# A change to a kernel

A Trainium2 kernel in raw Bass for eight cores. Each change is traced through the code before it is run; then its result is given, and at the end why.

## The inputs

The reference program's inputs, by name, type and shape, before any split over the cores:

~~~text
L0_attn_x: float32 [8, 2048, 2048]
L0_attn_Wi: float32 [128, 2048]
L0_attn_Wo: float32 [2048, 128]
L0_attn_A_log: float32 [128, 16]
L0_attn_Wb: float32 [16, 128]
L0_attn_Wc: float32 [16, 128]
L0_attn_Wdt: float32 [128, 128]
L0_attn_b_dt: float32 [128]
L0_attn_Wg: float32 [128, 2048]
L0_ffn_w_norm: float32 [2048]
L0_ffn_w_gv: float32 [16384, 2048]
L0_ffn_w_out: float32 [2048, 8192]
~~~

## The kernel

This version passes the check below. Parts that the changes do not touch are left out, as marked.

~~~python
import contextlib
import numpy as np
import concourse.bass as bass
import concourse.mybir as mybir
from concourse.bass_utils import run_bass_kernel_spmd
F32 = mybir.dt.float32
BF16 = mybir.dt.bfloat16
FP8 = mybir.dt.float8e4
FP16 = mybir.dt.float16
ALU = mybir.AluOpType
AF = mybir.ActivationFunctionType
AX = mybir.AxisListType
S = 2048
D = 2048
NSC = 128
KST = 16
H = 8192
TS = 512
NTS = S // TS
DC = D // 128
HC = H // 128
NT = S // 128
HALF = S // 2
# ... lines 24 to 30 stand in the diff
        self.n = 0
        self.items = []
        self.seen = {}
    def wait(self, *tokens):
        for tok in tokens:
            if tok is None:
                continue
            h, v = tok
            if self.seen.get(id(h), 0) >= v:
                continue
            self.seen[id(h)] = v
            self.items.append((None, h, v))
    def do(self, fn, count=True):
        if count:
            self.n += 1
        self.items.append((fn, self.h if count else None, 1))
        return (self.h, self.n)
    def dma(self, slot, fn):
        slot.n += 16
        self.items.append((fn, slot.h, 16))
        return (slot.h, slot.n)
# ... lines 52 to 63 left out
def build_program():
    nc = bass.Bass("TRN2", target_bir_lowering=False)
    st = contextlib.ExitStack()
    def din(name, shape):
        return nc.dram_tensor(name, shape, F32, kind="ExternalInput").ap()
    xq = din("xq", [NTS, 4, 128, 4 * TS])
    xn = din("xn", [NT, 128, D])
# ... lines 71 to 73 left out
    wbT = din("wbT", [NSC, KST])
    wcT = din("wcT", [NSC, KST])
    woT = din("woT", [NSC, D])
    alog = din("alog", [NSC, KST])
    bdt = din("bdt", [NSC, 1])
    wnrep = din("wnrep", [128, D])
    wgvt = din("wgvt", [HC, 2, 128, DC * 128])
    woutT = din("woutT", [HC, 128, D])
    out = nc.dram_tensor("out", [NT, 128, D], F32, kind="ExternalOutput").ap()
# ... lines 83 to 89 stand in the diff
    po = Queue(st, nc, "sPOOL")
    sp = Queue(st, nc, "sSP")
    def slot(name):
        return Slot(st, nc, name)
    def sb(stack, name, shape, dt, side="left"):
        return stack.enter_context(nc.sbuf_tensor(name, shape, dt, side=side))
    def ps(stack, name, shape, dt=F32):
        return stack.enter_context(nc.psum_tensor(name, shape, dt))
    onesf = sb(st, "onesf", [128, 128], F32)
    identf = sb(st, "identf", [128, 128], F32)
    identb = sb(st, "identb", [128, 128], BF16)
    magn = sb(st, "magn", [128, 1], F32)
    magp = sb(st, "magp", [128, 1], F32)
# ... lines 103 to 105 left out
    accg = sb(st, "accg", [128, 2 * HC], F32)
    acco = sb(st, "acco", [128, 2 * HC], F32)
    red2 = sb(st, "red2", [128, 2], F32)
    wsc = sb(st, "wsc", [128, 8], F32)
    st1 = sb(st, "st1", [128, 16 * NT], F32)
    hcl = sb(st, "hcl", [128, NT], F32)
    c1c = sb(st, "c1c", [128, NT], F32)
    c2c = sb(st, "c2c", [128, NT], F32)
    SUM, SSQ, MU, MU2, VAR, SD, RS, V1, V2, SD2, RI, GM, HM, RH, SR, SUMB = range(16)
    def col(kind, i, n=1):
# ... lines 116 to 127 stand in the diff
    rcount = [-NFRONT % RING]
    def ring_load(src):
        s = rcount[0] % RING
        rcount[0] += 1
        ap = rap[s]
        sp.wait(*rfree[s])
        tok = sp.dma(rslot[s], lambda e: e.dma_start(out=ap, in_=src))
        rfree[s] = []
        return s, ap, tok
    one = [slot(f"ld{i}") for i in range(4)]
# ... lines 138 to 145 left out
    wbc_b = sb(sB, "wbc_b", [NSC, 2 * KST], BF16, "right")
    alog_s = sb(sB, "alog_s", [NSC, KST], F32, "right")
    carry = sb(sB, "carry", [NSC, KST], F32, "right")
# ... lines 149 to 151 left out
    w_s = sb(sB, "w_s", [NSC, 2 * TS], F32, "right")
    sp2 = sb(sB, "sp2", [NSC, TS], F32, "right")
    ak = sb(sB, "ak", [NSC, 3 * TS], F32, "right")
    uk = sb(sB, "uk", [NSC, 2 * TS], F32, "right")
    stk = sb(sB, "stk", [NSC, 2 * TS], F32, "right")
# ... lines 157 to 163 stand in the diff
    wnb = sb(sA, "wnb", [128, D], F32)
    pA = contextlib.ExitStack()
    pz = ps(pA, "pz", [NSC, TS])
    pg = ps(pA, "pg", [NSC, TS])
    pb = ps(pA, "pb", [NSC, TS])
    pc = ps(pA, "pc", [NSC, TS])
    py = ps(pA, "py", [NSC, TS])
    pwo = ps(pA, "pwo", [128, 2 * TS])
    ptr = ps(pA, "ptr", [128, D // 2], BF16)
    xslot = [slot(f"xn{i}") for i in range(NX)]
    def chain(*fns):
        for f in fns:
            t = dv.do(f)
            dv.wait(t)
        return t
    t_small = None
    for ap, src in ((wdt_f[:], wdtT), (wbc_f[:, 0:KST], wbT), (wbc_f[:, KST:2 * KST], wcT),
                    (alog_s[:], alog), (bdt_s[:], bdt)):
# ... lines 182 to 184 left out
    po.wait(t_one)
# ... lines 186 to 188 left out
    po.wait(t_idf)
    t_idb = po.do(lambda e: e.tensor_copy(out=identb[:], in_=identf[:]))
    t_magp = dv.do(lambda e: e.memset(magp[:], MAGIC))
# ... lines 192 to 194 left out
    def cast_in(src, out, eng=dv):
        s, ap, tok = ring_load(src)
        eng.wait(tok)
# ... lines 198 to 204 left out
    def abs_act(n=1):
        for _ in range(n):
            i = g_next[0]
            if i >= len(g_tiles) - 2:
                return
            g_next[0] += 1
            s, ap, tok = ring_load(wgvt[g_tiles[i]])
            ac.wait(tok)
            t_absa[0] = ac.do(lambda e, ap=ap, i=i: e.activation(out=ap, in_=ap, func=AF.Abs,
                                                     accum_out=accg[:, i:i + 1]))
            rfree[s].append(t_absa[0])
    def abs_dve(n=1, keep=False):
        for _ in range(n):
# ... lines 218 to 221 left out
            s, ap, tok = ring_load(wgvt[g_tiles[i]])
            dv.wait(tok)
# ... lines 224 to 229 left out
    t_cast, t_zg, t_zb, t_gs, t_dtm, t_dt, t_w, t_sp = {}, {}, {}, {}, {}, {}, {}, {}
# ... lines 231 to 236 left out
    def zg_mm(q, c):
        pe.wait(t_cast[(q, c)], t_wib, t_wgb)
        if c == 0:
            pe.wait(t_w.get(q - 1), t_dt.get(q - 1))
# ... lines 241 to 246 left out
    def zg_out(q):
        ac.wait(t_zg[q], t_pcl.get(q - 2))
        t_zb[q] = ac.do(lambda e: e.copy(out=half(zbf, q), in_=pz[:]))
        ac.wait(t_ybf.get(q - 2))
# ... lines 251 to 253 left out
    def softplus(q):
        d = half(dt_s, q)
        ac.wait(t_dtm[q], t_small, t_akl.get(q - 2))
        ac.do(lambda e: e.activation(out=d, in_=pg[:], func=AF.Relu, bias=bdt_s[:]))
        ac.wait(t_dt.get(q - 1))
# ... lines 259 to 267 left out
    def dt_w(q):
# ... lines 269 to 271 left out
        dv.wait(t_dt[q], t_uk.get(16 * q - 17))
        t_w[q] = dv.do(lambda e: e.tensor_mul(out=half(w_s, q), in0=d, in1=pz[:]))
    NSTEP = 4 * KST
    t_ak, t_uk, t_st, t_p, t_pb, t_pc, t_y = {}, {}, {}, {}, {}, {}, {}
# ... lines 276 to 278 left out
    def emit_ak(t):
        q, k = divmod(t, KST)
        po.wait(t_na[0], t_dt[q], t_st.get(t - 3))
# ... lines 282 to 286 left out
    def emit_bc(t, dst, c, kept, after):
        q, k = divmod(t, KST)
        pe.wait(t_wbc, t_zb[q], after)
# ... lines 290 to 294 left out
    def emit_uk(t):
        q = t // KST
        dv.wait(t_pb[t], t_w[q])
        t_uk[t] = dv.do(lambda e: e.tensor_mul(out=half(uk, t), in0=half(w_s, q), in1=pb[:]))
    def scan_dve(t):
        q, k = divmod(t, KST)
        dv.wait(t_ak[t], t_uk[t], t_cy.get(t - KST), t_car)
# ... lines 302 to 306 left out
        dv.wait(t_st[t], t_pc[t], t_y.get(t - 2))
# ... lines 308 to 310 left out
    def scan_pe(t):
        q, k = divmod(t, KST)
        if t + 2 < NSTEP:
            emit_bc(t + 2, pb, 0, t_pb, t_uk[t + 1])
        if t + 1 < NSTEP:
            emit_bc(t + 1, pc, KST, t_pc, t_p[t])
        pe.wait(t_p[t], t_idf)
        if k == 0:
            pe.wait(t_ybf.get(q - 1))
        t_y[t] = pe.do(lambda e: e.matmul(py[:], identf[:], half(pk, t), start=(k == 0),
                                          stop=(k == KST - 1)))
    def y_out(q):
        dv.wait(t_y[16 * q + 15], t_gs[q], t_ysp.get(q - 1))
# ... lines 324 to 329 stand in the diff
    t_rt, t_stat, t_scl = {}, {}, {}
    t_xn, t_s1, t_sq, t_g, t_gm, t_t, t_qb, t_tr, t_ev, t_wol = {}, {}, {}, {}, {}, {}, {}, {}, {}, {}
    def rs(i):
        return res[:, (i % NX) * D:(i % NX + 1) * D]
    def qbi(i):
        return qb[:, (i % 2) * D:(i % 2 + 1) * D]
    def xload(i):
        if i < NT:
            ac.wait(t_qb.get(i - NX))
            t_xn[i] = ac.dma(xslot[i % NX], lambda e: e.dma_start(out=rs(i), in_=xn[i]))
    def wo_mm(i, h):
        q = i // 4
        pe.wait(t_ybf[q], t_wob, t_s1.get((i, 0) if h else (i - 1, 1)))
        for c in range(2):
            t_wol[(i, h)] = pe.do(lambda e, c=c: e.matmul(
                pwo[:, c * TS:(c + 1) * TS], half(ybf, q)[:, (i % 4) * 128:(i % 4 + 1) * 128],
                wo_s[:, (2 * h + c) * TS:(2 * h + c + 1) * TS], start=True, stop=True),
                count=(c == 1))
        if i % 4 == 3 and h == 1:
            t_wol[q] = t_wol[(i, h)]
    def add_res(i, h):
        r = rs(i)[:, h * 1024:(h + 1) * 1024]
        dv.wait(t_wol[(i, h)], t_xn[i])
        t_s1[(i, h)] = dv.do(lambda e: e.scalar_tensor_tensor(
            out=r, in0=pwo[:], scalar=1.0, in1=r, op0=ALU.mult, op1=ALU.add,
            accum_out=col(SUMB if h else SUM, i)))
    def square(i):
        ac.wait(t_s1[(i, 0)], t_s1[(i, 1)], t_sq.get(i - 1))
        t_sq[i] = ac.do(lambda e: e.activation(out=sqj[:], in_=rs(i), func=AF.Square,
                                               accum_out=col(SSQ, i)))
    def root(i0, k, dst, src):
        c = lambda kind: col(kind, i0, 2)
        ac.wait(t_stat[(i0, k)], t_eps)
        t_rt[(i0, k)] = ac.do(lambda e: e.activation(out=c(dst), in_=c(src), func=AF.Sqrt,
                                                     bias=epsc[:]))
# ... lines 365 to 402 left out
    def round_act(i):
        ac.wait(t_t[i], t_mag, t_tr.get((i - 2, 1)))
        t_qb[i] = ac.do(lambda e: e.activation(out=qbi(i), in_=rs(i), func=AF.Identity,
                                               bias=magn[:]))
    def trans(i, h):
        pe.wait(t_qb[i], t_idb, t_ev.get((i, 0) if h else (i - 1, 1)))
# ... lines 409 to 510 left out
    po.wait(t_wob)
# ... lines 512 to 523 left out
    for t in range(NSTEP + 16 + 6):
        q, k = divmod(t, KST)
        if t < NSTEP:
            scan_dve(t)
            scan_pe(t)
            if q + 1 < 4:
# ... lines 530 to 534 left out
                    zg_out(q + 1)
                elif k == 11:
                    softplus(q + 1)
                elif k == 13:
# ... lines 539 to 546 stand in the diff
                y_out(q)
                wo_mm(4 * q, 0)
        elif t >= NSTEP + 8:
            abs_dve(1)
        if t == NSTEP + 3:
            dv.wait(t_ak[NSTEP - 1], t_y[NSTEP - 1], t_pc[NSTEP - 1], t_ysp[3], (dv.h, dv.n))
            sB.close()
            Ta = sb(sQ, "Ta", [128, 3 * 8 * TS], FP16, "right")
            Bop = [bops(0, Ta), None]
            tsum = bsums(0, Ta)
# ... lines 557 to 559 left out
    dv.wait(t_ev[(NT - 1, 1)], t_qb[NT - 1], t_s1[(NT - 1, 1)], t_wol[3])
    sA.close()
    Tb = sb(sQ, "Tb", [128, 3 * 8 * TS], FP16, "right")
    sA = contextlib.ExitStack()
    dg = sb(sA, "dg", [128, 2 * TS], F32)
# ... lines 565 to 567 left out
    for b in range(NTS):
# ... lines 569 to 577 left out
        pe.wait(t, t_one, t_c1[b - 2] if b >= 2 else t_uk[NSTEP - 1], t_p[NSTEP - 1])
# ... lines 579 to 590 left out
    pe.wait(t, t_one, t_s1[(NT - 1, 1)])
# ... lines 592 to 597 left out
    t_mq = chain(lambda e: e.tensor_scalar_mul(out=wsc[:, 2:3], in0=wsc[:, 0:1], scalar1=1.0 / QB),
                 lambda e: e.tensor_scalar(out=c1c[:], in0=hcl[:], scalar1=wsc[:, 2:3],
                                           scalar2=None, op0=ALU.mult))
    t_pend = [t_ev[(NT - 1, 1)], t_mq, (pe.h, pe.n), (ac.h, ac.n), t_ysp[3]]
    pA.close()
    sA.close()
    sR.close()
    sF = contextlib.ExitStack()
    Mx = sb(sF, "Mx", [128, S], F32)
    NW = 3
    wop = sb(sF, "wop", [128, NW * 7 * 1024], FP8)
    wa21 = sb(sF, "wa21", [128, 1024], FP8)
    sn = sb(sF, "sn", [128, 4 * TS], F32)
# ... lines 611 to 618 stand in the diff
    oslot = [slot(f"qs{i}") for i in range(NO)]
    hslot = [slot(f"half{i}") for i in range(NHALF)]
    hfree = [[] for _ in range(NHALF)]
    hcount = [4]
    def half_load(src):
        s = hcount[0] % NHALF
        hcount[0] += 1
        ap = ring[:, s * 1024:(s + 1) * 1024]
        sp.wait(*hfree[s])
        tok = sp.dma(hslot[s], lambda e: e.dma_start(out=ap, in_=src))
        hfree[s] = []
        return s, ap, tok
# ... lines 631 to 633 left out
    GATE, VAL = 1, 0
# ... lines 635 to 644 left out
    def tern_half(jp, h, i, src=None, eng=None):
        s, ap, tok = src or half_load(wsrc(jp, h, i))
        eng = eng or po
        eng.wait(tok, t_mq)
# ... lines 649 to 651 left out
        ac.wait(t, t_as.get("A21") if i == 2 else None, before(jp, h))
        t_A[(jp, h, i)] = ac.do(lambda e: e.activation(out=out, in_=ap, func=AF.Sign,
                                                       bias=magn[:], saturate=False))
        hfree[s].append(t_A[(jp, h, i)])
    t_as = {}
    def wsums(jp, h):
        A = lambda n: aop(jp, h, n)
        def tt(o, x, y, op):
            t_as[(jp, h, o)] = dv.do(lambda e: e.tensor_tensor(out=A(o), in0=x, in1=y, op=op,
                                                                    saturate=False))
            return t_as[(jp, h, o)]
# ... lines 663 to 667 left out
        t = tt("S2", A("S1"), A("A11"), ALU.subtract)
        dv.wait(t)
        tt("S4", A("A12"), A("S2"), ALU.subtract)
    o_abs, t_qo, t_os = {}, {}, {}
    def osrc(i):
        return woutT[i // 2][:, (i % 2) * 1024:(i % 2 + 1) * 1024]
    def abs_half(i):
        s, ap, tok = half_load(osrc(i))
        ac.wait(tok)
# ... lines 677 to 699 stand in the diff
        t = dv.do(lambda e: e.tensor_reduce(out=red2[:, 1:2], in_=acco[:], axis=AX.X, op=ALU.add))
        pe.wait(t)
        t = pe.do(lambda e: e.matmul(bank[:, 0:1], onesf[:], red2[:, 1:2], start=True, stop=True))
        dv.wait(t)
        t_so[0] = chain(lambda e: e.tensor_scalar(
            out=wsc[:, 3:4], in0=bank[:, 0:1], scalar1=1.0 / (H * D), scalar2=EPS,
            op0=ALU.mult, op1=ALU.max))
        t_rd_o[0] = t_so[0]
        t_so[0] = chain(lambda e: e.reciprocal(out=wsc[:, 4:5], in_=wsc[:, 3:4]),
# ... lines 709 to 712 left out
    CH = (("P1", PA, "A11", "B11", True), ("P7", PD, "S3", "T3", True),
# ... lines 714 to 717 left out
    t_pr, t_sn, t_x, t_y, t_e, t_u, t_us, t_ua, t_mxx = {}, {}, {}, {}, {}, {}, {}, {}, {}
# ... lines 719 to 721 left out
    def products(n, xs):
        jp, tp, h = n // 4, (n // 2) % 2, 1 - n % 2
        for x in xs:
            name, b, a, t2, first = CH[x]
            if b == PA:
                pe.wait({"P1": t_y.get(n - 2), "P6": t_sn.get((n, "p1")),
                         "P5": t_sn.get((n, "u2"))}[name])
                if name == "P1":
                    pe.wait(t_sn.get((n - 2, "u4")), t_rd_o[0])
            elif b == PD:
                pe.wait(t_red.get(0) if n == NSET - 1 else None)
                pe.wait(t_x.get(n - 2) if first else t_sn[(n, "p7")])
            else:
                pe.wait((t_x if b == PB else t_y).get(n - 2))
            pe.wait(t_A[(jp, h, A_TOK[a])] if a in A_TOK else t_as[(jp, h, a)])
            pe.wait(t_T[(tp, int(t2[1]))] if t2[0] == "T" else None)
            w, m, o = aop(jp, h, a), Bop[tp][t2], bank(h, b)
            for k in range(8):
                t_pr[(n, name)] = pe.do(lambda e, k=k, w=w, m=m, o=o, first=first: e.matmul(
                    o, w[:, k * 128:(k + 1) * 128], m[:, k * TS:(k + 1) * TS],
                    start=(first and k == 0), stop=(k == 7), skip_group_check=not first),
                    count=(k == 7))
            if n == 4 * (HC // 4) - 1 and x == 2:
                mean_o(bank(GATE, PC))
        if tp == 1 and xs[-1] == 6:
            t_setend[(jp, h)] = t_pr[(n, "P5")]
    SN = {"p1": (0, "P1", PA), "u2": (1, "P6", PA), "u4": (2, "P5", PA), "p7": (3, "P7", PD)}
    def snap(n, name):
        h = 1 - n % 2
        i, prod, b = SN[name]
        ac.wait(t_pr[(n, prod)], (t_x if i < 2 else t_y).get(n - 1))
# ... lines 753 to 760 left out
    def combine(n, v):
        h, p, snv, sgv, uv, m, q = parts(n, v)
        o = sgv if h == GATE else uv
        if v == 0:
            dv.wait(t_pr[(n, "P2")], t_pr[(n, "P4")], t_sn[(n, "p1")], t_sn[(n, "u2")])
        else:
            dv.wait(t_pr[(n, "P3")], t_pr[(n, "P5")], t_sn[(n, "p7")], t_sn[(n, "u4")])
        dv.wait(t_mxx.get((n - 1, v)) if h == GATE else t_us.get(m - NU))
# ... lines 769 to 786 left out
    def through(n, v):
# ... lines 788 to 791 left out
        else:
            jp = n // 4
            ac.wait(t_u[m])
            t_us[m] = ac.dma(uslot[m % NU], lambda e: e.dma_start(
                out=u_sp[4 * q:4 * q + 4, jp].rearrange("t p w -> p t w"),
                in_=uv.rearrange("p (t w) -> p t w", t=4)))
            t_ua[m] = ac.do(lambda e: e.activation(out=sgv, in_=uv, func=AF.Abs))
    def largest(n, v):
        h, p, snv, sgv, uv, m, q = parts(n, v)
        o = Mx[:, q * TS:(q + 1) * TS].rearrange("p (t w) -> p t w", t=4)
        a = sgv.rearrange("p (t j w) -> p j t w", j=2, t=4)
        dv.wait(t_ua[m], t_mx0, t_mxx.get((n - 4, v)))
# ... lines 804 to 821 stand in the diff
        pe.wait(*(t_mxx[(n, v)] for n in (NSET - 3 + 2 * g,) for v in (0, 1)),
                t_x[NSET - 3 + 2 * g], t_y[NSET - 3 + 2 * g])
        for i in range(8):
            t_tr2[g] = pe.do(lambda e, i=i: e.transpose(
                bank2(h, 0)[:, i * 128:(i + 1) * 128],
                Mx[:, (8 * g + i) * 128:(8 * g + i + 1) * 128], identf[:]), count=(i == 7))
        dv.wait(t_tr2[g])
        t_red[g] = dv.do(lambda e: e.tensor_reduce(
            out=hcl[:, 8 * g:8 * g + 8].rearrange("p (t w) -> p t w", w=1),
            in_=bank2(h, 0).rearrange("p (t w) -> p t w", t=8), axis=AX.X, op=ALU.max))
# ... lines 832 to 834 left out
    def stage_scales(g):
        s = slice(8 * g, 8 * g + 8)
        c = lambda kind: col(kind, 8 * g, 8)
        dv.wait(t_red[g])
        t_sc[g] = chain(
            lambda e: e.tensor_mul(out=c2c[:, s], in0=hcl[:, s], in1=c1c[:, s]),
            lambda e: e.tensor_scalar_max(out=c2c[:, s], in0=c2c[:, s], scalar1=EPS),
            lambda e: e.reciprocal(out=hcl[:, s], in_=c2c[:, s]),
            lambda e: e.scalar_tensor_tensor(out=hcl[:, s], in0=hcl[:, s], scalar=QB,
                                             in1=c1c[:, s], op0=ALU.mult, op1=ALU.mult),
            lambda e: e.tensor_scalar(out=c2c[:, s], in0=c2c[:, s], scalar1=wsc[:, 5:6],
                                      scalar2=None, op0=ALU.mult),
            lambda e: e.tensor_scalar_mul(out=c(V1), in0=c(RS), scalar1=2.0),
            lambda e: e.scalar_tensor_tensor(out=c(V2), in0=c(MU), scalar=-1.0, in1=c(V1),
                                             op0=ALU.mult, op1=ALU.mult),
# ... lines 850 to 860 stand in the diff
            pe.wait(t_dgs[(g, k)], t_red[g], t_x[NSET - 2 + g], t_y[NSET - 2 + g])
            o = bank2(h, 2 - 2 * k)
# ... lines 863 to 869 stand in the diff
                    out=s2b[:, 2 * g * TS:2 * (g + 1) * TS], in_=o))
            else:
# ... lines 872 to 966 stand in the diff
                  dv if i % 2 == 0 else po)
    wsums(0, GATE)
    NSET = 2 * HC
    n_o = [0, 0]
    def job(n, i):
        jp, s = divmod(n, 4)
        if s in (0, 2) or jp == HC // 2 - 1:
            if jp < HC // 4:
# ... lines 975 to 981 left out
    for n in range(NSET):
# ... lines 983 to 1013 left out
        snap(n, "u2")
        if n == 0:
            tern_half(0, VAL, 3)
            t_mx0 = po.do(lambda e: e.memset(Mx[:], 0.0))
            wsums(0, VAL)
        if n == 0:
            job(n, 0)
        job(n, 1)
        job(n, 2)
        job(n, 3)
# ... lines 1024 to 1095 stand in the diff
    blk = st.enter_context(nc.Block())
    blk.tensor(pe.emit)
    blk.vector(dv.emit)
    blk.scalar(ac.emit)
    blk.gpsimd(po.emit)
    blk.sync(sp.emit)
# ... lines 1102 to 1133 left out
~~~

## The check

Each version is built for the chip and then run in the instruction-level simulator with its race detector on. The run must end, and the outputs must be finite and agree with the reference within bounds. A version can fail by a data race, a semaphore race, a deadlock, NaN or inf, wrong values, a read of memory that it has not written, or a refusal by the build. The simulator fills memory that was never written with NaN and refuses most reads of bytes that still belong to an earlier tile. The race detector takes semaphore waits and drains, with what follows from them, as order. Queue order serves between TensorE's matmuls and transposes, except in the row-tile case below; on another engine it does not order a compute instruction's write after an earlier compute instruction's read, whatever the distance. It also counts as data races, when nothing orders them, two engines on one PSUM bank and 32-partition quadrant, reads included; two matmuls from different row tiles of one tiling mode into one bank and quadrant; and two Pool instructions in which different Q7 cores both read or both write the same 16 partitions, the cores being counted from each operand's start partition. A wait on an engine's compute instruction covers its earlier compute instructions. Most reads of SBUF or PSUM bytes last written under another tensor's name are refused, padding included.

## Change 1, to the kernel above

~~~diff
--- before.py
+++ after.py
@@ -24,7 +24,7 @@
 EPS = 1e-5
 QB = 127.0
 MAGIC = 12582912.0
-RING = 5
+RING = 4
 class Queue:
     def __init__(self, stack, nc, name):
         self.h = stack.enter_context(nc.semaphore(name))
@@ -83,7 +83,8 @@
     u_sp = nc.dram_tensor("u_sp", [NT, HC // 2, 128, 256], F32, kind="Internal").ap()
     y_sp = nc.dram_tensor("y_sp", [NSC, S], F32, kind="Internal").ap()
     wo_sp = nc.dram_tensor("wo_sp", [NSC, D], BF16, kind="Internal").ap()
-    qo_sp = nc.dram_tensor("qo_sp", [HC, 128, D // 2], BF16, kind="Internal").ap()
+    wq_sp = nc.dram_tensor("wq_sp", [2, 4, 128, 8 * 7 * 256], BF16, kind="Internal").ap()
+    r_sp = nc.dram_tensor("r_sp", [NT, 128, D // 2], F32, kind="Internal").ap()
     pe = Queue(st, nc, "sPE")
     dv = Queue(st, nc, "sDVE")
     ac = Queue(st, nc, "sACT")
@@ -116,12 +117,12 @@
         return st1[:, kind * NT + i:kind * NT + i + n]
     sQ = contextlib.ExitStack()
     q1 = sb(sQ, "q1", [128, NTS * DC * TS], FP16)
-    NHALF = 5
+    NHALF = 4
     ring = sb(sQ, "ring", [128, NHALF * 1024], F32)
     sR = contextlib.ExitStack()
-    ringb = sb(sR, "ringb", [128, 3 * 2048], F32)
+    ringb = sb(sR, "ringb", [128, 2 * 2048], F32)
     rap = [ring[:, 0:2048], ring[:, 2048:4096]] + [ringb[:, i * 2048:(i + 1) * 2048]
-                                                   for i in range(3)]
+                                                   for i in range(2)]
     rslot = [slot(f"ring{i}") for i in range(RING)]
     rfree = [[] for _ in range(RING)]
     NFRONT = 2 + 16 + 1 + 2 * HC - 2
@@ -157,7 +158,7 @@
     pk = sb(sB, "pk", [NSC, 2 * TS], F32, "right")
     yf = sb(sB, "yf", [NSC, TS], F32, "right")
     ybf = sb(sA, "ybf", [NSC, 2 * TS], BF16)
-    NX = 3
+    NX = 4
     res = sb(sA, "res", [128, NX * D], F32)
     qb = sb(sA, "qb", [128, 2 * D], BF16)
     sqj = sb(sA, "sqj", [128, D], BF16)
@@ -324,6 +325,7 @@
         t_yf[q] = dv.do(lambda e: e.tensor_mul(out=yf[:], in0=py[:], in1=half(gsil, q)))
         dv.wait(t_yf[q], t_wol.get(q - 2))
         t_ybf[q] = dv.do(lambda e: e.tensor_copy(out=half(ybf, q), in_=yf[:]))
+    def y_store(q):
         po.wait(t_yf[q])
         t_ysp[q] = po.dma(one[2], lambda e: e.dma_start(
             out=y_sp[:, q * TS:(q + 1) * TS], in_=yf[:]))
@@ -539,8 +541,10 @@
                     dt_w(q + 1)
         if t + 2 < NSTEP:
             emit_ak(t + 2)
+        if t % KST == 1 and 0 < q <= 4:
+            y_store(q - 1)
+        abs_act(2 if t < NSTEP and t % 4 == 3 else 1)
         roots(t)
-        abs_act(2 if t < NSTEP and t % 4 == 3 else 1)
         tiles(t)
         if t < NSTEP:
             if k == KST - 1:
@@ -611,8 +615,8 @@
     sg = sb(sF, "sg", [128, 4 * TS], F32)
     NU = 3
     ub = sb(sF, "ub", [128, NU * 2 * TS], F32)
-    NO = 4
-    qo_t = sb(sF, "qo_t", [128, NO * 1024], FP8)
+    NO = 2
+    qo_t = sb(sF, "qo_t", [128, NO * 7 * TS], FP8)
     pF = contextlib.ExitStack()
     pvg = ps(pF, "pvg", [128, 8 * TS])
     uslot = [slot(f"us{i}") for i in range(NU)]
@@ -677,23 +681,32 @@
         o_abs[i] = ac.do(lambda e: e.activation(out=ap, in_=ap, func=AF.Abs,
                                                 accum_out=acco[:, i:i + 1]))
         hfree[s].append(o_abs[i])
-    def tern_o(i):
-        s, ap, tok = half_load(osrc(i))
+    def tern_o(k):
+        p, r = divmod(k, 2)
+        dp, j = divmod(p, HC // 2)
+        s, ap, tok = half_load(osrc(2 * (j + r * HC // 2) + dp))
         ac.wait(tok, t_so[0], t_magp)
         t = ac.do(lambda e: e.activation(out=ap, in_=ap, func=AF.Identity, scale=wsc[:, 4:5],
                                          bias=magp[:]))
-        if i >= 1:
-            store_o(i - 1)
-        ac.wait(t, t_os.get(i - NO))
-        t_qo[i] = ac.do(lambda e: e.activation(out=qo_t[:, (i % NO) * 1024:(i % NO + 1) * 1024],
-                                               in_=ap, func=AF.Sign, bias=magn[:],
-                                               saturate=False))
-        hfree[s].append(t_qo[i])
-    def store_o(i):
-        ac.wait(t_qo[i])
-        t_os[i] = ac.dma(oslot[i % NO], lambda e: e.dma_start(
-            out=qo_sp[i // 2][:, (i % 2) * 512:(i % 2 + 1) * 512],
-            in_=qo_t[:, (i % NO) * 1024:(i % NO + 1) * 1024].bitcast(BF16)))
+        ac.wait(t, t_os.get(p - NO))
+        tile = qo_t[:, (p % NO) * 7 * TS:(p % NO + 1) * 7 * TS]
+        t_qo[k] = ac.do(lambda e: e.activation(out=tile[:, r * 1024:(r + 1) * 1024], in_=ap,
+                                               func=AF.Sign, bias=magn[:], saturate=False))
+        hfree[s].append(t_qo[k])
+        if r == 1:
+            b = lambda i: tile[:, i * TS:(i + 1) * TS]
+            tt = lambda o, u, v: po.do(lambda e: e.tensor_tensor(
+                out=b(o), in0=b(u), in1=b(v), op=ALU.subtract, saturate=False))
+            po.wait(t_qo[k - 1], t_qo[k])
+            t1 = tt(4, 1, 0)
+            t3 = tt(6, 3, 1)
+            po.wait(t1)
+            t2 = tt(5, 3, 4)
+            po.wait(t2, t3)
+            po.wait(tt(1, 2, 5))
+            t_os[p] = po.dma(oslot[p % NO], lambda e: e.dma_start(
+                out=wq_sp[dp, j // 8][:, (j % 8) * 1792:(j % 8 + 1) * 1792],
+                in_=tile.bitcast(BF16)))
     t_so = [None]
     def mean_o(bank):
         dv.wait(o_abs[2 * HC - 1])
@@ -804,18 +817,28 @@
         t = dv.do(lambda e: e.tensor_max(out=o, in0=a[:, 0], in1=o))
         dv.wait(t)
         t_mxx[(n, v)] = dv.do(lambda e: e.tensor_max(out=o, in0=a[:, 1], in1=o))
+    GB = 8 * 7 * TS
     qoa = q1[:].bitcast(FP8)
+    wgr = [qoa[:, 0:GB], qoa[:, 32768:32768 + GB], None, None]
+    yr = qoa[:, GB:32768].bitcast(BF16)
+    uu = qoa[:, 32768 + GB:65536].bitcast(F32)
     s2b = c1b
-    yr, wo2 = ring[:, 3072:4096].bitcast(BF16), ring[:, 4096:5120].bitcast(BF16)
-    ta32 = Ta[:, 0:4 * D].bitcast(F32)
-    dg2 = ta32[:, D:2 * D]
-    q2c = ([Ta[:, 4 * D + k * 1024:4 * D + (k + 1) * 1024].bitcast(BF16) for k in range(4)] +
-           [Tb[:, k * 1024:(k + 1) * 1024].bitcast(BF16) for k in range(12)])
-    qslot = [slot(f"qo{i}") for i in range(16)]
-    stslot = [slot(f"ust{i}") for i in range(3)]
+    aops = [Ta[:, 0:7 * 1024], Tb[:, 0:7 * 1024]]
+    wo2 = Ta[:, 7168:8192].bitcast(BF16)
+    y32 = Ta[:, 8192:12288].bitcast(F32)
+    sqd = Tb[:, 7168:8192].bitcast(BF16)
+    lts = [None, Tb[:, 8192:12288].bitcast(F32)]
+    dg2 = [Ta[:, 0:4096].bitcast(F32), lts[1]]
+    wslot = [slot(f"wq{i}") for i in range(4)]
+    stslot = [slot(f"ust{i}") for i in range(4)]
     ltslot = [slot(f"lnt{i}") for i in range(2)]
+    rhslot = slot("rh")
     otslot = [slot(f"out{i}") for i in range(2)]
-    t_qo_in, t_ust, t_q2, t_mm2, t_lnt, t_out, t_r2, t_rd = {}, {}, {}, {}, {}, {}, {}, {}
+    ohslot = slot("outh")
+    NG = 64
+    t_row = [None]
+    t_w, t_ust, t_mul, t_add, t_A2, t_pd, t_fr = {}, {}, {}, {}, {}, {}, {}
+    t_lt, t_r, t_sq2, t_lst, t_rh, t_rst, t_wo2, t_Y = {}, {}, {}, {}, {}, {}, {}, {}
     t_red, t_tr2, t_sc, t_dgs, t_rows, t_s2b, t_yr = {}, {}, {}, {}, {}, {}, {}
     t_y0 = [None]
     def stage_max(g, h):
@@ -850,11 +873,12 @@
             lambda e: e.reciprocal(out=c(HM), in_=c2c[:, s]),
             lambda e: e.tensor_mul(out=c(HM), in0=c(HM), in1=c(V1)))
     def stage_diags(g):
-        dv.wait(t_sc[g], t_rows.get(0), t_pr[(NSET - 3, "P5")])
+        dv.wait(t_sc[g], t_rows.get(0), t_pr[(NSET - (3 if g == 0 else 1), "P5")])
+        dg = dg2[g]
         for k, ap in enumerate((hcl, col(HM, 0, NT))):
             for i in range(8):
                 t_dgs[(g, k)] = dv.do(lambda e, i=i, k=k, ap=ap: e.tensor_scalar(
-                    out=dg2[:, (8 * k + i) * 128:(8 * k + i + 1) * 128], in0=identf[:],
+                    out=dg[:, (8 * k + i) * 128:(8 * k + i + 1) * 128], in0=identf[:],
                     scalar1=ap[:, 8 * g + i:8 * g + i + 1], scalar2=None, op0=ALU.mult))
     def stage_rows(g, h):
         for k in (0, 1):
@@ -863,7 +887,7 @@
             for b in range(2):
                 t = t_rows[g] = pe.do(lambda e, b=b, o=o, k=k: e.matmul(
                     o[:, b * TS:(b + 1) * TS], onesf[:],
-                    dg2[:, (2 * k + b) * TS:(2 * k + b + 1) * TS], start=True, stop=True))
+                    dg2[0][:, (2 * k + b) * TS:(2 * k + b + 1) * TS], start=True, stop=True))
             if k == 0:
                 ac.wait(t, t_e[(NSET - 2, 0)], t_e[(NSET - 2, 1)])
                 t_s2b[g] = ac.do(lambda e, o=o: e.copy(
@@ -872,95 +896,268 @@
                 dv.wait(t, t_y0[0])
                 t_yr[g] = dv.do(lambda e, o=o: e.tensor_mul(
                     out=yr[:, 2 * g * TS:2 * (g + 1) * TS],
-                    in0=ta32[:, 2 * g * TS:2 * (g + 1) * TS], in1=o))
+                    in0=y32[:, 2 * g * TS:2 * (g + 1) * TS], in1=o))
     def first_loads():
         for f in hfree:
             sp.wait(*f)
-        sp.wait(t_pr[(NSET - 3, "P5")], *(t_os[i] for i in range(2 * HC - NO, 2 * HC)))
-        t_y0[0] = sp.dma(one[3], lambda e: e.dma_start(out=ta32[:, 0:S], in_=y_sp))
-        t_y0[0] = sp.dma(one[3], lambda e: e.dma_start(out=wo2, in_=wo_sp))
-        for b in range(4):
-            load_qo(b)
-    def load_u(i, c):
-        m = 8 * i + c
-        if m == 0:
+        sp.wait(t_pr[(NSET - 3, "P5")], *(t_os[p] for p in range(HC - NO, HC)))
+        t_y0[0] = sp.dma(one[3], lambda e: e.dma_start(out=y32, in_=y_sp))
+        load_wo2(0)
+        load_u(0)
+        load_w(0, 0)
+    def load_wo2(dp):
+        t_wo2[dp] = sp.dma(one[3], lambda e: e.dma_start(out=wo2,
+                                                         in_=wo_sp[:, dp * 1024:(dp + 1) * 1024]))
+    def load_w(dp, g):
+        for h in range(2):
+            t_w[(dp, g, h)] = sp.dma(wslot[g], lambda e, h=h: e.dma_start(
+                out=wgr[g][:, h * GB // 2:(h + 1) * GB // 2].bitcast(BF16),
+                in_=wq_sp[dp, g][:, h * GB // 4:(h + 1) * GB // 4]))
+    def split(G):
+        return G // 32, (G // 4) % 8, G % 4
+    PARTS = ((0, 0), (0, 1), (1, 0), (1, 1))
+    AOPS = {"A11": 0, "A12": 1, "A22": 2, "A21": 3, "S1": 3, "S2": 4, "S3": 5, "S4": 6}
+    USER = {"A11": "P1", "A12": "P2", "A22": "P4", "A21": "P5", "S2": "P6", "S3": "P7", "S4": "P3"}
+    def a2(G, name):
+        c = AOPS[name] * 1024
+        return aops[G % 2][:, c:c + 1024]
+    def load_u(G):
+        if G >= NG:
+            return
+        dp, v, g = split(G)
+        if G == 0:
             sp.wait(*(t_us[k] for k in range(NSET - 2 - NU, NSET - 2)))
-        sp.wait(t_q2.get(m - 3))
-        t_ust[m] = sp.dma(stslot[m % 3], lambda e: e.dma_start(
-            out=ring[:, (m % 3) * 1024:(m % 3 + 1) * 1024].rearrange("p (j w) -> p j w", j=4),
-            in_=u_sp[i, 4 * c:4 * c + 4].rearrange("j p w -> p j w")))
-    def load_qo(b):
-        if b == 4:
-            sp.wait(t_pr[(NSET - 1, "P5")])
-        o = (qoa if b < 8 else qob)[:, b % 8 * 4 * D:(b % 8 + 1) * 4 * D]
-        t_qo_in[b] = sp.dma(qslot[b], lambda e: e.dma_start(
-            out=o.bitcast(BF16).rearrange("p (j w) -> p j w", j=4),
-            in_=qo_sp[4 * b:4 * b + 4].rearrange("j p w -> p j w")))
-    def quant(i, c):
-        m = 8 * i + c
-        uc = ring[:, (m % 3) * 1024:(m % 3 + 1) * 1024]
-        u3 = uc.rearrange("p (j w) -> p j w", j=8)
-        sc = s2b[:, i * 128:(i + 1) * 128].rearrange("p (j w) -> p j w", j=1).broadcast_to(
-            (128, 8, 128))
-        dv.wait(t_ust[m], t_s2b[i // 8])
-        t = dv.do(lambda e: e.tensor_tensor(out=u3, in0=u3, in1=sc, op=ALU.mult))
-        dv.wait(t, t_mm2.get(i - 2), t_pr[(NSET - (3 if m < 4 else 1), "P5")])
-        t_q2[m] = dv.do(lambda e: e.tensor_scalar(
-            out=q2c[(i % 2) * 8 + c], in0=uc, scalar1=MAGIC, scalar2=-MAGIC, op0=ALU.add,
-            op1=ALU.add))
-    def po_(i):
-        return pvg[:, (i % 2) * D:(i % 2 + 1) * D]
-    def lt(i):
-        return ta32[:, (i % 2) * D:(i % 2 + 1) * D]
-    def mm2_begin(i):
-        pe.wait(t_rd.get(i - 2), t_yr[i // 8], t_s2b[i // 8], t_y0[0],
-                t_yr.get(1), t_s2b.get(1))
-        for b in range(4):
-            pe.do(lambda e, b=b: e.matmul(
-                po_(i)[:, b * TS:(b + 1) * TS], yr[:, i * 128:(i + 1) * 128],
-                wo2[:, b * TS:(b + 1) * TS], start=True, stop=False), count=False)
-    def mm2(i, c):
-        pe.wait(t_q2[8 * i + c])
-        for j in range(8 * c, 8 * c + 8):
-            if i == 0 and j % 4 == 0:
-                pe.wait(t_qo_in[j // 4])
-            w = (qoa if j < HC // 2 else qob)[:, j % (HC // 2) * D:(j % (HC // 2) + 1) * D]
-            for b in range(4):
-                t = pe.do(lambda e, j=j, b=b, w=w: e.matmul(
-                    po_(i)[:, b * TS:(b + 1) * TS],
-                    q2c[(i % 2) * 8 + c][:, j % 8 * 128:(j % 8 + 1) * 128],
-                    w[:, b * TS:(b + 1) * TS],
-                    start=False, stop=(j == HC - 1)), count=(j == HC - 1 and b == 3))
-        t_mm2[i] = t
-    def load_ln(i):
-        sp.wait(t_out.get(i - 2), t_yr[1])
-        t = sp.dma(ltslot[i % 2], lambda e: e.dma_start(out=lt(i), in_=xn[i]))
-        ac.wait(t)
-        t_lnt[i] = ac.do(lambda e: e.activation(out=lt(i), in_=lt(i), func=AF.Identity,
-                                                scale=col(V1, i), bias=col(V2, i)))
-    def finish(i):
-        dv.wait(t_mm2[i], t_lnt[i])
-        t_r2[i] = dv.do(lambda e: e.scalar_tensor_tensor(
-            out=lt(i), in0=po_(i), scalar=c2c[:, i:i + 1], in1=lt(i), op0=ALU.mult, op1=ALU.add,
-            accum_out=col(SUM, i)))
-        ac.wait(t_r2[i])
-        t_rd[i] = ac.do(lambda e: e.activation(out=po_(i), in_=lt(i), func=AF.Square,
-                                               accum_out=col(SSQ, i)))
-        c = lambda k: col(k, i)
-        dv.wait(t_r2[i])
-        chain(lambda e: e.tensor_scalar_mul(out=c(MU), in0=c(SUM), scalar1=1.0 / D),
+        if G == 16:
+            sp.wait(*(t_us[k] for k in range(NSET - NU, NSET)))
+        for k, (a, b) in enumerate(PARTS):
+            sp.wait(t_A2.get((G - 1, k)))
+            t_ust[(G, k)] = sp.dma(stslot[k], lambda e, k=k, a=a, b=b: e.dma_start(
+                out=ring[:, k * 1024:(k + 1) * 1024].rearrange("p (j w) -> p j w", j=4),
+                in_=u_sp[2 * v + a, 4 * (4 * b + g):4 * (4 * b + g) + 4].rearrange(
+                    "j p w -> p j w")))
+    def mult(G):
+        if G >= NG:
+            return
+        dp, v, g = split(G)
+        for k, (a, b) in enumerate(PARTS):
+            i = 2 * v + a
+            u3 = ring[:, k * 1024:(k + 1) * 1024].rearrange("p (j w) -> p j w", j=8)
+            sc = s2b[:, i * 128:(i + 1) * 128].rearrange("p (j w) -> p j w", j=1).broadcast_to(
+                (128, 8, 128))
+            dv.wait(t_ust[(G, k)], t_s2b[0 if i < 8 else 2 + (i - 8) // 4])
+            t_mul[(G, k)] = dv.do(lambda e, u3=u3, sc=sc: e.tensor_tensor(
+                out=u3, in0=u3, in1=sc, op=ALU.mult))
+    def rounds(G):
+        if G >= NG:
+            return
+        for k in range(4):
+            uc = ring[:, k * 1024:(k + 1) * 1024]
+            ac.wait(t_mul[(G, k)], t_magp)
+            t_add[(G, k)] = ac.do(lambda e, uc=uc: e.activation(
+                out=uc, in_=uc, func=AF.Identity, bias=magp[:]))
+        for k, (a, b) in enumerate(PARTS):
+            name = f"A{a + 1}{b + 1}"
+            uc = ring[:, k * 1024:(k + 1) * 1024]
+            ac.wait(t_add[(G, k)], t_pd.get((G - 2, USER[name])), t_A2.get((G - 2, "S4")),
+                    t_rows[0] if G == 0 else t_pr[(NSET - 1, "P5")] if G == 1 else None)
+            t_A2[(G, k)] = t_A2[(G, name)] = ac.do(lambda e, uc=uc, name=name: e.activation(
+                out=a2(G, name), in_=uc, func=AF.Identity, bias=magn[:]))
+    def asums(G):
+        if G >= NG:
+            return
+        def tt(o, x, y, op):
+            dv.wait(t_pd.get((G - 2, USER.get(o, "P5"))))
+            t_A2[(G, o)] = dv.do(lambda e: e.tensor_tensor(out=a2(G, o), in0=a2(G, x),
+                                                           in1=a2(G, y), op=op))
+            return t_A2[(G, o)]
+        dv.wait(*(t_A2[(G, k)] for k in range(4)))
+        t = tt("S3", "A11", "A21", ALU.subtract)
+        dv.wait(t)
+        t = tt("S1", "A21", "A22", ALU.add)
+        dv.wait(t)
+        t = tt("S2", "S1", "A11", ALU.subtract)
+        dv.wait(t)
+        tt("S4", "A12", "S2", ALU.subtract)
+    def prep(G):
+        mult(G)
+        rounds(G)
+        asums(G)
+    SEQ = (("P1", "A11", 0), ("P2", "A12", 2), ("P6", "S2", 5), ("P7", "S3", 6), ("P5", "S1", 4),
+           ("P4", "A22", 1), ("P3", "S4", 3))
+    YB = {"P2": (0, 0), "P3": (0, 1), "P4": (1, 0), "Y": (1, 1)}
+    BK = {"P1": 0, "P2": 1, "P6": 2, "P7": 3, "P5": 4, "P4": 5, "P3": 6, "Y": 7}
+    def bk2(name):
+        return pvg[:, BK[name] * TS:(BK[name] + 1) * TS]
+    def wo_y(G, name, stop):
+        dp, v, g = split(G)
+        a, b = YB[name]
+        i = 2 * v + a
+        pe.wait(t_yr[0 if i < 8 else 2 + (i - 8) // 4], t_wo2[dp], t_fr.get((G // 4 - 1, name)),
+                t_row[0] if name == "Y" else None)
+        t_Y[(G, name)] = pe.do(lambda e: e.matmul(bk2(name), yr[:, i * 128:(i + 1) * 128],
+                                                  wo2[:, b * TS:(b + 1) * TS], start=True,
+                                                  stop=stop))
+    def group(G):
+        dp, v, g = split(G)
+        if G == 0:
+            pe.wait(t_s2b[0], t_yr[0])
+        for n, (name, an, w) in enumerate(SEQ):
+            pe.wait(t_A2[(G, an)])
+            if g == 0:
+                pe.wait(t_fr.get((G // 4 - 1, name)))
+                if G == 0 and n == 4:
+                    pe.wait(t_x[NSET - 1], t_y[NSET - 1])
+                if name in YB:
+                    wo_y(G, name, False)
+            for j in range(8):
+                if v == 0 and j % 4 == 0:
+                    pe.wait(t_w[(dp, g, j // 4)])
+                o = (j * 7 + w) * TS
+                t_pd[(G, name)] = pe.do(lambda e, j=j, o=o, an=an, name=name: e.matmul(
+                    bk2(name), a2(G, an)[:, j * 128:(j + 1) * 128], wgr[g][:, o:o + TS],
+                    start=(g == 0 and j == 0 and name not in YB), stop=(g == 3 and j == 7)),
+                    count=(j == 7))
+        if g == 3:
+            wo_y(G, "Y", True)
+    def ltap(v, a, b=None):
+        o = lts[v % 2]
+        return o[:, a * 1024:(a + 1) * 1024] if b is None else \
+            o[:, a * 1024 + b * TS:a * 1024 + (b + 1) * TS]
+    def load_lt(V):
+        dp, v = divmod(V, 8)
+        sp.wait(t_lst.get(V - 2))
+        for a in range(2):
+            i = 2 * v + a
+            t = sp.dma(ltslot[V % 2], lambda e, a=a, i=i: e.dma_start(
+                out=ltap(V, a), in_=xn[i][:, dp * 1024:(dp + 1) * 1024]))
+        t_lt[V] = t
+    def scale_lt(V):
+        v = V % 8
+        for a in range(2):
+            i = 2 * v + a
+            ac.wait(t_lt[V])
+            t_lt[(V, a)] = ac.do(lambda e, a=a, i=i: e.activation(
+                out=ltap(V, a), in_=ltap(V, a), func=AF.Identity, scale=col(V1, i),
+                bias=col(V2, i)))
+    def combos(V):
+        dp, v = divmod(V, 8)
+        G = 4 * V + 3
+        u2, u3 = uu[:, 0:TS], uu[:, TS:2 * TS]
+        def add(a, b, src, tok, last=False):
+            i = 2 * v + a
+            dv.wait(tok, t_lt[(V, a)], t_r.get((V, a, b)))
+            kw = {"accum_out": accg[:, (2 * dp + b) * 16 + i:(2 * dp + b) * 16 + i + 1]} if last else {}
+            t_r[(V, a, b)] = dv.do(lambda e: e.scalar_tensor_tensor(
+                out=ltap(V, a, b), in0=src, scalar=c2c[:, i:i + 1], in1=ltap(V, a, b),
+                op0=ALU.mult, op1=ALU.add, **kw))
+            return t_r[(V, a, b)]
+        def tt(o, x, y, *toks):
+            dv.wait(*toks)
+            t = dv.do(lambda e: e.tensor_add(out=o, in0=x, in1=y))
+            dv.wait(t)
+            return t
+        pd = lambda name: t_pd[(G, name)]
+        fr = lambda name, t: t_fr.__setitem__((V, name), t)
+        add(0, 0, bk2("P1"), pd("P1"))
+        fr("P2", add(0, 0, bk2("P2"), pd("P2"), True))
+        t_c = ac_copy(V, u3)
+        t = tt(u2, bk2("P6"), u3, pd("P6"), t_c)
+        fr("P1", t)
+        fr("P6", t)
+        fr("P7", tt(u3, bk2("P7"), u2, pd("P7")))
+        tt(u2, bk2("P5"), u2, pd("P5"))
+        add(1, 1, u3, None)
+        fr("P5", add(1, 1, bk2("P5"), pd("P5")))
+        fr("P4", add(1, 0, bk2("P4"), pd("P4")))
+        add(1, 0, u3, None, True)
+        fr("P3", add(0, 1, bk2("P3"), pd("P3")))
+        add(0, 1, u2, None, True)
+        fr("Y", add(1, 1, bk2("Y"), t_Y[(G, "Y")], True))
+    def ac_copy(V, o):
+        ac.wait(t_pd[(4 * V + 3, "P1")], t_r.get((V - 1, 1, 0)))
+        t = t_fr[(V, "P1c")] = ac.do(lambda e: e.copy(out=o, in_=bk2("P1")))
+        return t
+    def squares(V):
+        dp, v = divmod(V, 8)
+        for a in range(2):
+            i = 2 * v + a
+            ac.wait(t_r[(V, a, 0)], t_r[(V, a, 1)], t_sq2.get((V, 0)), t_sq2.get((V - 1, 1)))
+            t_sq2[(V, a)] = ac.do(lambda e, a=a, i=i: e.activation(
+                out=sqd, in_=ltap(V, a), func=AF.Square,
+                accum_out=acco[:, 16 * dp + i:16 * dp + i + 1]))
+        if dp == 0:
+            for a in range(2):
+                po.wait(t_r[(V, a, 0)], t_r[(V, a, 1)], t_sq2[(V, 1)])
+                t_lst[V] = t_rst[2 * v + a] = po.dma(otslot[V % 2], lambda e, a=a: e.dma_start(
+                    out=r_sp[2 * v + a], in_=ltap(V, a)))
+    def load_rh(V):
+        v = V % 8
+        sp.wait(t_rh.get(("out", V - 1)), t_yr[3], *(t_rst[k] for k in range(12, 16)))
+        for a in range(2):
+            t_rh[V] = sp.dma(rhslot, lambda e, a=a: e.dma_start(
+                out=y32[:, a * 1024:(a + 1) * 1024], in_=r_sp[2 * v + a]))
+    def normal(V):
+        v = V % 8
+        i = 2 * v
+        c = lambda k: col(k, i, 2)
+        ag = lambda k: accg[:, k * 16 + i:k * 16 + i + 2]
+        dv.wait(t_r[(V, 0, 0)], t_r[(V, 1, 1)], t_r[(V, 0, 1)], t_r[(V, 1, 0)])
+        chain(lambda e: e.tensor_add(out=c(SUM), in0=ag(0), in1=ag(1)),
+              lambda e: e.tensor_add(out=c(SUM), in0=c(SUM), in1=ag(2)),
+              lambda e: e.tensor_add(out=c(SUM), in0=c(SUM), in1=ag(3)),
+              lambda e: e.tensor_scalar_mul(out=c(MU), in0=c(SUM), scalar1=1.0 / D),
               lambda e: e.tensor_mul(out=c(MU2), in0=c(MU), in1=c(MU)))
-        dv.wait(t_rd[i])
-        t = chain(lambda e: e.scalar_tensor_tensor(out=c(VAR), in0=c(SSQ), scalar=1.0 / D,
+        dv.wait(t_sq2[(V, 0)], t_sq2[(V, 1)], t_sq2[(V - 8, 1)])
+        t = chain(lambda e: e.tensor_add(out=c(SSQ), in0=acco[:, i:i + 2],
+                                         in1=acco[:, 16 + i:18 + i]),
+                  lambda e: e.scalar_tensor_tensor(out=c(VAR), in0=c(SSQ), scalar=1.0 / D,
                                                    in1=c(MU2), op0=ALU.mult, op1=ALU.subtract))
         ac.wait(t)
         t = ac.do(lambda e: e.activation(out=c(SD), in_=c(VAR), func=AF.Sqrt, bias=epsc[:]))
         dv.wait(t)
-        chain(lambda e: e.reciprocal(out=c(RS), in_=c(SD)))
-        t = dv.do(lambda e: e.tensor_scalar(out=lt(i), in0=lt(i), scalar1=c(MU), scalar2=c(RS),
-                                            op0=ALU.subtract, op1=ALU.mult))
-        po.wait(t)
-        t_out[i] = po.dma(otslot[i % 2], lambda e: e.dma_start(out=out[i], in_=lt(i)))
+        t = chain(lambda e: e.reciprocal(out=c(RS), in_=c(SD)),
+                  lambda e: e.scalar_tensor_tensor(out=c(RI), in0=c(MU), scalar=-1.0, in1=c(RS),
+                                                   op0=ALU.mult, op1=ALU.mult))
+        for a in range(2):
+            rh = y32[:, a * 1024:(a + 1) * 1024]
+            ac.wait(t, t_rh[V])
+            th = ac.do(lambda e, a=a, rh=rh: e.activation(
+                out=rh, in_=rh, func=AF.Identity, scale=col(RS, i + a), bias=col(RI, i + a)))
+            tl = dv.do(lambda e, a=a: e.tensor_scalar(
+                out=ltap(V, a), in0=ltap(V, a), scalar1=col(RS, i + a), scalar2=col(RI, i + a),
+                op0=ALU.mult, op1=ALU.add))
+            po.wait(th)
+            t_rh[("out", V)] = po.dma(ohslot, lambda e, a=a, rh=rh: e.dma_start(
+                out=out[i + a][:, 0:1024], in_=rh))
+            po.wait(tl)
+            t_lst[V] = po.dma(otslot[V % 2], lambda e, a=a: e.dma_start(
+                out=out[i + a][:, 1024:2048], in_=ltap(V, a)))
+    def late_max(b):
+        pe.wait(*(t_mxx[(NSET - 1, v)] for v in (0, 1)), t_x[NSET - 1], t_y[NSET - 1],
+                t_red.get(("late", b - 1)))
+        for i in range(4):
+            t = pe.do(lambda e, i=i: e.transpose(
+                bk2("Y")[:, i * 128:(i + 1) * 128],
+                Mx[:, (8 + 4 * b + i) * 128:(8 + 4 * b + i + 1) * 128], identf[:]),
+                count=(i == 3))
+        t_tr2[1] = t
+        dv.wait(t)
+        t_red[1] = t_red[("late", b)] = dv.do(lambda e: e.tensor_reduce(
+            out=hcl[:, 8 + 4 * b:12 + 4 * b].rearrange("p (t w) -> p t w", w=1),
+            in_=bk2("Y").rearrange("p (t w) -> p t w", t=4), axis=AX.X, op=ALU.max))
+    def late_row(k, b, after):
+        pe.wait(t_dgs[(1, k)], after, t_fr.get((0, "Y")))
+        t = t_rows[1] = pe.do(lambda e: e.matmul(
+            bk2("Y"), onesf[:], dg2[1][:, (2 * k + b) * TS:(2 * k + b + 1) * TS], start=True,
+            stop=True))
+        s = slice((2 + b) * TS, (3 + b) * TS)
+        if k == 0:
+            ac.wait(t)
+            t_s2b[2 + b] = ac.do(lambda e: e.copy(out=s2b[:, s], in_=bk2("Y")))
+            return t_s2b[2 + b]
+        dv.wait(t, t_y0[0])
+        t_yr[2 + b] = dv.do(lambda e: e.tensor_mul(out=yr[:, s], in0=y32[:, s], in1=bk2("Y")))
+        return t_yr[2 + b]
     for i in (0, 2, 1, 3):
         s, ap, tok = w_tok[(i // 2, GATE)]
         tern_half(0, GATE, i, (2 * s + i % 2, ap[:, (i % 2) * 1024:(i % 2 + 1) * 1024], tok),
@@ -1024,72 +1221,95 @@
         if n >= 1 and n % 2 == 0:
             largest(n - 1, 0)
         if n == NSET - 2:
-            store_o(2 * HC - 1)
             largest(n - 1, 1)
             first_loads()
         products(n, [4])
         if n == NSET - 2:
             stage_max(0, VAL)
         if n == NSET - 1:
+            products(n, [5])
             stage_rows(0, GATE)
-            for c in range(2):
-                load_u(0, c)
-                quant(0, c)
-            load_u(0, 2)
+            prep(0)
         combine(n, 0)
         if n == NSET - 2:
             stage_scales(0)
         elif n >= 1 and n % 2 == 0:
             largest(n - 1, 1)
-        products(n, [5, 6])
+        products(n, [5, 6] if n < NSET - 1 else [6])
         snap(n, "u4")
     combine(NSET - 1, 1)
     through(NSET - 1, 0)
     through(NSET - 1, 1)
     largest(NSET - 1, 0)
     largest(NSET - 1, 1)
-    for b in (4, 5):
-        load_qo(b)
-    load_u(0, 3)
-    for b in (6, 7):
-        load_qo(b)
-    quant(0, 2)
-    quant(0, 3)
-    mm2_begin(0)
-    mm2(0, 0)
-    mm2(0, 1)
-    stage_max(1, VAL)
-    t_bnd = [t_tr2[1], (dv.h, dv.n), (ac.h, ac.n), (po.h, po.n)]
+    sp.wait(t_pr[(NSET - 1, "P5")])
+    load_w(0, 1)
+    load_u(1)
+    t_bnd = [(dv.h, dv.n), (ac.h, ac.n), (po.h, po.n)]
     t_bnd += [t_us[m] for m in range(NSET - NU, NSET)]
-    t_bnd += [t_os[i] for i in range(2 * HC - NO, 2 * HC)]
+    mult(1)
+    rounds(1)
+    group(0)
+    late_max(0)
+    asums(1)
     sF.close()
     s2 = contextlib.ExitStack()
-    qob = sb(s2, "qob", [128, HC // 2 * D], FP8)
+    lts[0] = sb(s2, "lt0", [128, D], F32)
+    qob = sb(s2, "qob", [128, 2 * GB], FP8)
+    wgr[2], wgr[3] = qob[:, 0:GB], qob[:, GB:2 * GB]
     sp.wait(*t_bnd)
+    load_w(0, 2)
+    load_u(2)
+    mult(2)
+    rounds(2)
+    group(1)
+    late_max(1)
+    asums(2)
     stage_scales(1)
     stage_diags(1)
-    for c in range(4, 8):
-        load_u(0, c)
-        load_qo(2 * c)
-        load_qo(2 * c + 1)
-        quant(0, c)
-        mm2(0, c - 2)
-        if c == 5:
-            stage_rows(1, VAL)
-    mm2(0, 6)
-    mm2(0, 7)
-    for i in range(NT):
-        if i:
-            mm2_begin(i)
-            for c in range(8):
-                mm2(i, c)
-        load_ln(i)
-        if i + 1 < NT:
-            for c in range(8):
-                load_u(i + 1, c)
-                quant(i + 1, c)
-        finish(i)
-    sp.wait(t_out[NT - 1], t_out[NT - 2])
+    load_w(0, 3)
+    load_u(3)
+    sp.wait(t_red[1])
+    load_lt(0)
+    scale_lt(0)
+    mult(3)
+    rounds(3)
+    group(2)
+    asums(3)
+    t_row[0] = late_row(0, 0, None)
+    for G in range(3, NG):
+        dp, v, g = split(G)
+        V = G // 4
+        load_u(G + 1)
+        if g == 1 and V > 1:
+            load_lt(V)
+        if g == 1 and dp == 1:
+            load_rh(V)
+        group(G)
+        if v == 7 and dp == 0:
+            sp.wait(t_pd[(G, "P3")])
+            load_w(1, g)
+            if g == 3:
+                sp.wait(t_Y[(G, "Y")])
+                load_wo2(1)
+        mult(G + 1)
+        rounds(G + 1)
+        if g == 3:
+            combos(V)
+        asums(G + 1)
+        if g == 3:
+            squares(V)
+            if dp == 1:
+                normal(V)
+        if g == 2 and V > 1:
+            scale_lt(V)
+        if 4 <= G < 7:
+            t_row[0] = late_row((G - 3) // 2, (G - 3) % 2, t_row[0])
+        if G == 6:
+            sp.wait(t_row[0])
+            load_lt(1)
+            scale_lt(1)
+    sp.wait(t_lst[15], t_lst[14], t_rh[("out", 15)])
     s2.close()
     pF.close()
     sQ.close()
~~~

### Trace

1. The hunks in order.
- RING 5→4, NHALF 5→4, ringb loses one buffer of 8192 bytes per partition, and NX goes 3→4 (res gains 8192 bytes).
- qo_sp is replaced by wq_sp and r_sp in DRAM.
- y_store is split out of y_out; abs_act moves before roots.
- qo_t becomes 2 tiles of 7·TS fp8.
- tern_o now loads two halves per pair and lets Pool form the weight differences.
- The tail has new views of q1, Ta, Tb and ring, and new slots.
- stage_diags and stage_rows use dg2[0] or dg2[1].
- The old second matmul is replaced by load_u, mult, rounds, asums, group, combos, squares, normal, late_max and late_row, on PSUM banks 0 to 7 through bk2.
- The final driver runs G = 0..63.

2. Sizes. `ring` and `ringb` lose 4096 + 8192 bytes and `res` gains 8192. qo_t grows 3072 against ring's 4096. s2 holds lt0 (8192) plus qob (2·28672 = 57344), which is 65536, the same as the old qob (32·2048). No phase grows.

3. y_store. Does Pool's read of yf precede its next write? y_out(q) waits `t_ysp.get(q - 1)`. y_store(q-1) is emitted at k == 1 of the next q, so the token exists before y_out(q) at k = 15. At t = 65, q = 4, y_store(3) sets t_ysp[3] before `t == NSTEP + 3` reads it. Closed.

4. tern_o. k = 0..127, p = k//2. Blocks 0,1 come from r = 0 and 2,3 from r = 1. Pool writes block 4 = 1−0 and 6 = 3−1, waits t1, writes 5 = 3−4, waits t2 and t3, then overwrites 1 = 2−5. All reads of block 1 are waited on by then. The DMA waits the last subtraction. Reuse of the tile waits `t_os.get(p - NO)`. Sources and outputs are SBUF, legal for Pool. Closed.

5. Views. Ta has 12288 FP16: aops[0] 0..7168, wo2 7168..8192, y32 8192..12288, dg2[0] 0..4096. aops[0] overlaps dg2[0], and rounds(0) waits `t_rows[0]` before writing it. In q1 as fp8: wgr[0] 0..28672, yr up to 32768, wgr[1] 32768..61440, uu after that. The first half is loaded after P5 of NSET-3, and the second after `sp.wait(t_pr[(NSET - 1, "P5")])`. This matches the split by halves in the removed load_qo. In Tb, dg2[1] shares lts[1], and load_lt(1) waits `t_row[0]` at G = 6, which is then the last row token. Closed.

6. Freed memory. late_max(1) reads Mx after sF.close(). Mx is the first tensor of sF and lt0 the first of s2, both 8192 bytes, so the overlap is with lt0. lt0 is first written by load_lt(0), after `sp.wait(t_red[1])`, which follows the second late_max. The bytes are still Mx's last writes when read. wop under qob: SP has waited P5 of NSET-1 as well as t_bnd. Closed.

7. Group starts in PSUM. Banks 0..6 hold P1, P2, P6, P7, P5, P4, P3; bank 7 holds Y. Banks in YB start with wo_y, start=True; the others start with g == 0 and j == 0. Each bank holds one open group, so no start flag clears another group's bits. The old mm2_begin(0) used banks 0..3 after the GATE rows were evacuated, so banks 0..3 are GATE's. Group(0) waits t_s2b[0] and t_yr[0] for these, and at n == 4 waits t_x and t_y of NSET-1 for the VAL banks. Closed.

8. Bank 7. late_max(b) waits the previous late t_red. late_row(0,0) follows t_dgs, which follows t_red[1]. At G = 3 Y waits `t_row[0]`. Rows at G = 4, 5, 6 are (0,1), (1,0), (1,1); each waits the preceding row token and t_fr[(0,"Y")]. Y of G = 7 waits the last row. One engine at a time. Closed.

9. combos(0), called at G = 3. What do the engines do on bank 0? DVE emits `add(0, 0, bk2("P1"), pd("P1"))`, a scalar_tensor_tensor whose in0 is bank 0. Its waits are `dv.wait(tok, t_lt[(V, a)], t_r.get((V, a, b)))`: the PE token of P1, the ACT token of scale_lt, and nothing else. It then emits the P2 add on bank 1.
Next `t_c = ac_copy(V, u3)` emits on ACT `e.copy(out=o, in_=bk2("P1"))`, which also reads bank 0, on all 128 partitions.

10. Is the ACT copy ordered after the DVE add of P1? Its waits are `ac.wait(t_pd[(4 * V + 3, "P1")], t_r.get((V - 1, 1, 0)))`. For V = 0 the second is None; for V = 1 it is the previous block's last add to (1,0), earlier than this block's first add. Neither names t_r[(V,0,0)]. ACT's earlier work, rounds(4), waits `t_mul[(4, k)]`, and those DVE multiplications are emitted before combos, so they cover only DVE work before the add. No indirect wait covers it.

11. Is the DVE add ordered before or after the copy from the other side? t_c is waited only by the later `tt(u2, bk2("P6"), u3, pd("P6"), t_c)`. The add of P1 stands two DVE instructions earlier and its t_lt token is the scaling emitted before rounds(3). So both reads of bank 0 become ready from the same PE instruction, with no order between them. The Trainium skill's PSUM page says ScalarE and VectorE reads of one bank × quadrant collide, reads against reads included, and that the hardware does not arbitrate. The check counts that as a race.

12. The remaining places. u3 across V: the copy waits the preceding add(1,0), its last read; closed. Other banks in combos are read by DVE alone. squares reads SBUF only. r_sp reads wait t_rst 12..15, and Pool's otslot counts make them cover both parities. SP order at the tail: load_u(G+1) waits t_A2 of G, emitted one trip earlier, so no cycle appears. late_row is one engine at a time.

13. Weighing. The unordered DVE and ACT reads of bank 0 in combos occur at every V, first at G = 3, and depend on no left-out line. No earlier fault was found in steps 2 to 8. The forecast is a PSUM bank conflict, reported as a data race.

Verdict before the run: it fails with a data race (chance of passing: 5 in 100).

### Result

The version failed with a semaphore race.

~~~text
SemaphoreRace: DVE (I-16609) waits for semaphore $112 ld3 >= 16, which can be met by SP (I-26568) (incremented it to 16) and also by SP (I-26569) (incremented it to 32): on hardware the wait may pass after either.
~~~

## Trying a fix

The message names ld3, which is `one[3]`. `first_loads` issues two DMAs on it with no wait between them: y32 takes it to 16 (I-26568) and `load_wo2(0)` to 32 (I-26569). The change leaves `t_y0[0]` at the first count, so DVE's wait in `stage_rows` can pass on parts of both. The old code kept 32; a repair can wait for it again.

`load_w` repeats the slip: both halves share `wslot[g]`, and PE waits for the first half's count. One slot per half keeps that early start. `load_rh` waits for `t_rst[14]` (112) while the DMA to 128 is unordered; the odd tokens suffice.

Steps 9 to 11 found a separate fault, bank 0 read by DVE and ACT; `ac_copy` must wait for `t_r[(V, 0, 0)]`.

~~~diff
--- before.py
+++ after.py
@@ -830,5 +830,5 @@
     lts = [None, Tb[:, 8192:12288].bitcast(F32)]
     dg2 = [Ta[:, 0:4096].bitcast(F32), lts[1]]
-    wslot = [slot(f"wq{i}") for i in range(4)]
+    wslot = [slot(f"wq{i}") for i in range(8)]
     stslot = [slot(f"ust{i}") for i in range(4)]
     ltslot = [slot(f"lnt{i}") for i in range(2)]
@@ -904,4 +904,5 @@
         t_y0[0] = sp.dma(one[3], lambda e: e.dma_start(out=y32, in_=y_sp))
         load_wo2(0)
+        t_y0[0] = t_wo2[0]
         load_u(0)
         load_w(0, 0)
@@ -911,5 +912,5 @@
     def load_w(dp, g):
         for h in range(2):
-            t_w[(dp, g, h)] = sp.dma(wslot[g], lambda e, h=h: e.dma_start(
+            t_w[(dp, g, h)] = sp.dma(wslot[2 * g + h], lambda e, h=h: e.dma_start(
                 out=wgr[g][:, h * GB // 2:(h + 1) * GB // 2].bitcast(BF16),
                 in_=wq_sp[dp, g][:, h * GB // 4:(h + 1) * GB // 4]))
@@ -1075,5 +1076,5 @@
         fr("Y", add(1, 1, bk2("Y"), t_Y[(G, "Y")], True))
     def ac_copy(V, o):
-        ac.wait(t_pd[(4 * V + 3, "P1")], t_r.get((V - 1, 1, 0)))
+        ac.wait(t_pd[(4 * V + 3, "P1")], t_r[(V, 0, 0)])
         t = t_fr[(V, "P1c")] = ac.do(lambda e: e.copy(out=o, in_=bk2("P1")))
         return t
@@ -1093,5 +1094,5 @@
     def load_rh(V):
         v = V % 8
-        sp.wait(t_rh.get(("out", V - 1)), t_yr[3], *(t_rst[k] for k in range(12, 16)))
+        sp.wait(t_rh.get(("out", V - 1)), t_yr[3], t_rst[13], t_rst[15])
         for a in range(2):
             t_rh[V] = sp.dma(rhslot, lambda e, a=a: e.dma_start(
~~~

Each wait now names the last count in flight on its slot, and each weight half has its own. The four added semaphores are fewer than the change freed. The ACT copy follows both DVE adds to (0,0), which also follow the previous block's read of u3; DVE waits for the copy only afterwards, so no cycle forms. The risk is another fault in the long new tail, or one resting on left-out lines, that the first stop hid. Chance of passing: 73 in 100.

The patched version passed the check.

The run bears out the five hunks together; the patched version was not run on a chip. They cure the fault by ordering. None was tested alone, so the weight halves, the `t_rst` waits and bank 0 rest on the code. DVE's first wait on `t_y0[0]` now covers wo2 as well, which `stage_rows` does not read; a slot of its own for wo2 would spare that. `ac_copy` now also waits for the P2 add, more than bank 0 needs.

## Why change 1 failed

The DMA page of the Trainium skill gives the rule: each DMA adds 16 as its engines finish independently, so early completions of a second DMA on the slot can fill the count of the first. The old code also put both loads on `one[3]`, but the second assignment to `t_y0[0]` replaced the first token, so every wait was for the sum of both.

For bank 0 the rule is the check's own: two engines on one PSUM bank and quadrant need an order, reads included.

The hazard is real on trn2: the DMA page reports stale partitions on trn2 under such a wait, so `yr` could be formed from y32 that has not landed.

The trace in hindsight. No step visited the slots in `first_loads`. Step 5 took y32 and wo2 only as byte ranges. Counting `one[3]` would have shown that `t_y0[0]` keeps a token which is not the slot's last in flight.

Step 12 is right that the waits cover both parities, since `t_rst[13]` and `t_rst[15]` are the full counts of the two slots. It missed that the wait for `t_rst[14]` is for an intermediate count. The wait for `t_rst[12]` is skipped, since `load_lt(8)` has already made SP wait for `t_lst[6]`.

Step 13's forecast that a data race would be reported was wrong: "No earlier fault was found" held only because steps 2 to 8 had not checked the slot counts.

The bank conflict of steps 9 to 11 stands in the printed code, but the message does not report it: the run stopped at a wait that comes before any `combos`. The patched version lacks it, since `ac_copy` waits for `t_r[(V, 0, 0)]`, by then the token of the P2 add, which follows the P1 add on DVE. What the detector would have said of it alone is not run.

To carry over. When a change splits one combined DMA token into a token per load, check that no other DMA in flight increments the same slot; while both are in flight, a wait for an intermediate count does not show which transfer has landed.
